# A change to a kernel

A Trainium2 kernel in Tile. Each change is traced through the code before it is run; then its result is given, and at the end why.

## The inputs

From the reference program:

~~~python
kernel_name = 'mk_decoder_preln_d1_seqx_r2_3ebc81'
~~~

The reference program's inputs, by name, type and shape:

~~~text
x: float32 [4, 2048, 512]
ctx_1024: float32 [4, 77, 512]
L0_attn_log_dt: float32 [64]
L0_attn_log_Lambda_real: float32 [64]
L0_attn_Lambda_imag: float32 [64]
L0_attn_V: complex64 [64, 64]
L0_attn_Vinv: complex64 [64, 64]
L0_xattn_Wq: float32 [512, 512]
L0_xattn_Wk: float32 [512, 512]
L0_xattn_Wv: float32 [512, 512]
L0_xattn_Wo: float32 [512, 512]
L0_ffn_W_exp: float32 [512, 2048]
L0_ffn_b_exp: float32 [2048]
L0_ffn_up_weights: float32 [11, 1024, 2, 2]
L0_ffn_up_bias: float32 [2048]
L0_ffn_down_weights: float32 [11, 1024, 2, 2]
L0_ffn_W_con: float32 [2048, 512]
L0_ffn_b_con: float32 [512]
L0_ffn_down_bias: float32 [512]
~~~

## The kernel

This version passes the check below.

~~~python
import math
from contextlib import ExitStack
import numpy as np
import concourse.bass as bass
import concourse.tile as tile
from concourse import mybir
from concourse.masks import make_identity
from concourse._compat import with_exitstack
F32 = mybir.dt.float32
I32 = mybir.dt.int32
AF = mybir.ActivationFunctionType
ALU = mybir.AluOpType
AX = mybir.AxisListType
P = 128
T, B, D = 4, 2048, 512
NS = 64
NK, NH, DH = 77, 16, 32
HID = 2048
NC = D // P
NB = HID // P
NU = B // P
HC = D + 1
LOW = 7
HIGH = 4
LN_EPS = 1e-5
MAGIC = 12582912.0
def _f32(v):
    return float(np.float32(v))
def _split(v, bits, n):
    out = []
    for _ in range(n - 1):
        m, e = math.frexp(v)
        s = math.ldexp(math.trunc(m * 2.0 ** bits), e - bits)
        out.append(s)
        v -= s
    return out + [_f32(v)]
def _exp(nc, pool, out, x, n):
    k = pool.tile([NS, n], F32, tag=f"exp_k{n}", name="exp_k")
    r = pool.tile([NS, n], F32, tag=f"exp_r{n}", name="exp_r")
    p = pool.tile([NS, n], F32, tag=f"exp_p{n}", name="exp_p")
    ki = pool.tile([NS, n], I32, tag=f"exp_i{n}", name="exp_i")
    nc.vector.tensor_scalar(k, x, 1.0 / math.log(2.0), MAGIC, ALU.mult, ALU.add)
    nc.vector.tensor_scalar(k, k, -MAGIC, None, ALU.add)
    nc.vector.tensor_scalar(k, k, -126.0, 127.0, ALU.max, ALU.min)
    hi, lo = _split(math.log(2.0), 12, 2)
    nc.vector.scalar_tensor_tensor(r, k, -hi, x, ALU.mult, ALU.add)
    nc.vector.scalar_tensor_tensor(r, k, -lo, r, ALU.mult, ALU.add)
    nc.vector.tensor_scalar(p, r, 1.0 / math.factorial(8), None, ALU.mult)
    for i in range(7, 0, -1):
        nc.vector.scalar_tensor_tensor(p, p, 1.0 / math.factorial(i), r, ALU.add, ALU.mult)
    nc.vector.tensor_scalar(k, k, 127.0, 8388608.0, ALU.add, ALU.mult)
    nc.vector.tensor_copy(ki, k)
    nc.vector.scalar_tensor_tensor(out, p, 1.0, ki.bitcast(F32), ALU.add, ALU.mult)
def _recurrence_taps(nc, pool, psum, ssm_vec, ssm_vt, ssm_vinv, gt):
    vec = pool.tile([NS, 3], F32, name="vec")
    vt = pool.tile([NS, 3, NS], F32, name="vt")
    pz = pool.tile([NS, 2, 2 * NS], F32, tag="pz", bufs=2, name="pz")
    nc.sync.dma_start(out=vec, in_=ssm_vec)
    nc.sync.dma_start(out=vt[:, 0:2, :], in_=ssm_vt)
    nc.sync.dma_start(out=pz, in_=ssm_vinv)
    e = pool.tile([NS, 2], F32, name="e")
    _exp(nc, pool, e, vec[:, 0:2], 2)
    dt = e[:, 0:1]
    th = pool.tile([NS, 2], F32, name="th")
    nc.vector.tensor_tensor(th[:, 0:1], e[:, 1:2], dt, ALU.mult)
    nc.vector.tensor_scalar(th[:, 0:1], th[:, 0:1], -1.0, None, ALU.mult)
    nc.vector.tensor_tensor(th[:, 1:2], vec[:, 2:3], dt, ALU.mult)
    mag = pool.tile([NS, 1], F32, name="mag")
    _exp(nc, pool, mag, th[:, 0:1], 1)
    k = pool.tile([NS, 1], F32, name="k")
    r = pool.tile([NS, 2], F32, name="r")
    nc.vector.tensor_scalar(k, th[:, 1:2], 0.5 / math.pi, MAGIC, ALU.mult, ALU.add)
    nc.vector.tensor_scalar(k, k, -MAGIC, None, ALU.add)
    prev = th[:, 1:2]
    for c in _split(2.0 * math.pi, 8, 5):
        nc.vector.scalar_tensor_tensor(r[:, 0:1], k, -c, prev, ALU.mult, ALU.add)
        prev = r[:, 0:1]
    nc.vector.tensor_scalar(r[:, 0:1], r[:, 0:1], -3.1415925, 3.1415925, ALU.max, ALU.min)
    nc.vector.tensor_scalar(r[:, 1:2], r[:, 0:1], 0.5, None, ALU.mult)
    sn = pool.tile([NS, 2], F32, name="sn")
    nc.scalar.activation(sn, r, AF.Sin)
    az = pool.tile([NS, 2], F32, name="az")
    nc.vector.tensor_tensor(az[:, 0:1], sn[:, 1:2], sn[:, 1:2], ALU.mult)
    nc.vector.tensor_scalar(az[:, 0:1], az[:, 0:1], -2.0, 1.0, ALU.mult, ALU.add)
    nc.vector.tensor_tensor(az[:, 0:1], az[:, 0:1], mag, ALU.mult)
    nc.vector.tensor_tensor(az[:, 1:2], sn[:, 0:1], mag, ALU.mult)
    nc.vector.tensor_scalar(vt[:, 2, :], vt[:, 1, :], -1.0, None, ALU.mult)
    nc.vector.tensor_scalar(pz, pz, dt, None, ALU.mult)
    nc.gpsimd.memset(gt, 0.0)
    for j in range(T):
        ps = psum.tile([P, 512], F32, tag="f", name="ps_g")
        nc.tensor.matmul(ps[:, 0:NS], lhsT=pz[:, 0, :], rhs=vt[:, 0, :], start=True, stop=False)
        nc.tensor.matmul(ps[:, 0:NS], lhsT=pz[:, 1, :], rhs=vt[:, 2, :], start=False, stop=True)
        for h in range(2):
            q = slice(h * NS, (h + 1) * NS)
            nc.vector.tensor_scalar(gt[q, j, q], ps[q, 0:NS], 2.0, None, ALU.mult)
        if j == T - 1:
            break
        rr = psum.tile([P, 512], F32, tag="f", name="ps_rr")[0:NS, 0 : 2 * NS]
        ri = psum.tile([P, 512], F32, tag="f", name="ps_ri")[0:NS, 0 : 2 * NS]
        nc.tensor.matmul(rr, lhsT=vt[:, 0, :], rhs=pz[:, 0, :], start=True, stop=False)
        nc.tensor.matmul(rr, lhsT=vt[:, 2, :], rhs=pz[:, 1, :], start=False, stop=True)
        nc.tensor.matmul(ri, lhsT=vt[:, 0, :], rhs=pz[:, 1, :], start=True, stop=False)
        nc.tensor.matmul(ri, lhsT=vt[:, 1, :], rhs=pz[:, 0, :], start=False, stop=True)
        nxt = pool.tile([NS, 2, 2 * NS], F32, tag="pz", bufs=2, name="pz_next")
        ti = pool.tile([NS, 2, 2 * NS], F32, tag="ti", name="ti")
        nc.vector.tensor_scalar(ti[:, 0, :], ri, az[:, 1:2], None, ALU.mult)
        nc.vector.scalar_tensor_tensor(nxt[:, 0, :], rr, az[:, 0:1], ti[:, 0, :], ALU.mult, ALU.subtract)
        nc.vector.tensor_scalar(ti[:, 1, :], rr, az[:, 1:2], None, ALU.mult)
        nc.vector.scalar_tensor_tensor(nxt[:, 1, :], ri, az[:, 0:1], ti[:, 1, :], ALU.mult, ALU.add)
        pz = nxt
def _keys_values(nc, psum, ctx_t, wk_t, wv_t, kbd, vsb, room):
    wk = room[:, 0, :].rearrange("p (c e) -> p c e", c=NC)
    wv = room[:, 1, :].rearrange("p (c e) -> p c e", c=NC)
    ct = room[:, 2, 0 : NC * T * NK].rearrange("p (c k) -> p c k", c=NC)
    nc.sync.dma_start(out=ct, in_=ctx_t.rearrange("(c p) k -> p c k", p=P))
    nc.sync.dma_start(out=wk, in_=wk_t.rearrange("(c p) e -> p c e", p=P))
    nc.sync.dma_start(out=wv, in_=wv_t.rearrange("(c p) e -> p c e", p=P))
    nc.gpsimd.memset(kbd, 0.0)
    for g in range(NC):
        ps = psum.tile([P, 512], F32, tag="h", name="ps_k")
        for c in range(NC):
            nc.tensor.matmul(ps[:, 0 : T * NK], lhsT=wk[:, c, g * P : (g + 1) * P], rhs=ct[:, c, :],
                             start=c == 0, stop=c == NC - 1)
        for j in range(4):
            q = slice(j * DH, (j + 1) * DH)
            nc.vector.tensor_copy(kbd[q, :, g, j * NK : (j + 1) * NK],
                                  ps[q, 0 : T * NK].rearrange("p (b k) -> p b k", b=T))
    for b in range(T):
        ps = psum.tile([P, 512], F32, tag="h", name="ps_v")
        for c in range(NC):
            nc.tensor.matmul(ps[0:NK, :], lhsT=ct[:, c, b * NK : (b + 1) * NK], rhs=wv[:, c, :],
                             start=c == 0, stop=c == NC - 1)
        nc.scalar.copy(vsb[:, b, :], ps[0:NK, :])
def _low_products(nc, low, transposed):
    e, off = low[:, 0 : 2 * NB], 2 * NB
    for s in range(1, LOW):
        n = 2 ** s
        w = low[:, off : off + NB * 2 * n]
        off += NB * 2 * n
        if transposed:
            v, old = w.rearrange("p (x c) -> p x c", c=2), e.unsqueeze(2).to_broadcast([P, NB * n, 2])
        else:
            v = w.rearrange("p (b r x) -> p b r x", b=NB, r=2)
            old = e.rearrange("p (b x) -> p b x", b=NB).unsqueeze(2).to_broadcast([P, NB, 2, n])
        nc.gpsimd.tensor_tensor(v, v, old, ALU.mult)
        e = w
    return e.rearrange("p (b x) -> p b x", b=NB)
def _high_products(nc, pool, high, by_end):
    e = None
    for q in range(HIGH):
        n = 2 ** q
        h = NB // (2 * n)
        new = pool.tile([P, NB, 2 * n], F32, tag=f"hp{q}", name=f"hp{q}")
        if by_end and q == HIGH - 1:
            v = new.rearrange("p (t l) (h f g) -> p h f g t l", h=h, f=2, t=2)
        else:
            v = new.rearrange("p (h f g) (t l) -> p h f g t l", h=h, f=2, t=2)
        for f in range(2):
            for to in range(2):
                c = high[:, q, :, 2 * to + f].rearrange("p (h l) -> p h l", h=h)
                if q == 0:
                    nc.gpsimd.tensor_copy(v[:, :, f, 0, to, :], c)
                    continue
                old = e.rearrange("p (h f g) l -> p h f g l", h=h, f=2)
                for i in range(h):
                    nc.gpsimd.tensor_tensor(v[:, i, f, :, to, :], old[:, i, f],
                                            c[:, i, :].unsqueeze(1).to_broadcast([P, n, n]), ALU.mult)
        e = new
    return e
def _regrouped(nc, pool, scratch, e, name):
    nc.sync.dma_start(out=scratch.rearrange("(b j) k -> j b k", j=P), in_=e)
    out = pool.tile([P, NB, NB], F32, tag="hp", bufs=2, name=name)
    nc.sync.dma_start(out=out, in_=scratch.rearrange("(p m) k -> p m k", m=NB))
    return out
def _prepare(nc, pool, banks, dram, ident, wexp_t, up_low, up_high, up_bias, dn_low, dn_high, wcon, wup, wdn, bias):
    sub = P // NB
    rows = dram.tile([HID, D], F32, name="rows_up")
    rows_dn = dram.tile([HID, D], F32, name="rows_dn")
    brow = dram.tile([2, HID], F32, name="brow")
    hscr = [dram.tile([HID, NB], F32, name=f"hscr{i}") for i in range(2)]
    t = wdn
    mask = pool.tile([P, sub], F32, name="mask")
    nc.vector.tensor_reduce(mask, ident.rearrange("p (b i) -> p i b", i=sub), AX.X, ALU.add)
    def evict(i, out, ps):
        if i % 2:
            nc.scalar.copy(out, ps)
        else:
            nc.vector.tensor_copy(out, ps)
    def diagonal(hp, m):
        bd = pool.tile([P, NB, sub], F32, tag="bd", bufs=3, name="bd")
        nc.gpsimd.tensor_tensor(bd, hp[:, m, :].unsqueeze(2).to_broadcast([P, NB, sub]),
                                mask.unsqueeze(1).to_broadcast([P, NB, sub]), ALU.mult)
        return bd.rearrange("p b i -> p (b i)")
    low = pool.tile([P, NB * 2 * (P - 1)], F32, tag="lowc", name="low_up")
    high = pool.tile([P, HIGH, NB // 2, 4], F32, tag="highc", bufs=2, name="high_up")
    ub = pool.tile([P, NB], F32, name="ub")
    b1 = pool.tile([P, NB], F32, name="b1")
    b2 = pool.tile([P, NB], F32, name="b2")
    nc.sync.dma_start(out=low, in_=up_low)
    nc.sync.dma_start(out=high, in_=up_high)
    nc.sync.dma_start(out=ub, in_=up_bias)
    src = wexp_t.rearrange("(b p) d -> p b d", p=P)
    nc.sync.dma_start(out=b1, in_=src[:, :, D])
    for i in range(4):
        nc.sync.dma_start(out=t[:, 4 * i : 4 * i + 4, :], in_=src[:, 4 * i : 4 * i + 4, 0:D])
    yield
    e = _low_products(nc, low, False)
    hp = _regrouped(nc, pool, hscr[0], _high_products(nc, pool, high, False), "hp_up")
    yield
    pb = banks()
    for b in range(NB):
        ps = banks()
        nc.tensor.matmul(ps, lhsT=e[:, b, :], rhs=t[:, b, :], start=True, stop=True)
        nc.tensor.matmul(pb[:, b : b + 1], lhsT=e[:, b, :], rhs=b1[:, b : b + 1], start=True, stop=True)
        evict(b, t[:, b, :], ps)
        nc.sync.dma_start(out=rows[b * P : (b + 1) * P, :], in_=t[:, b, :])
        if b % 4 == 3:
            yield
    nc.vector.tensor_copy(b1, pb[:, 0:NB])
    nc.sync.dma_start(out=brow[0, :].rearrange("(b p) -> p b", p=P), in_=b1)
    nc.sync.dma_start(out=b2, in_=brow[0, :].rearrange("(p m) -> p m", m=NB))
    back = rows.rearrange("(p m) d -> p m d", m=NB)
    for i in range(4):
        nc.sync.dma_start(out=t[:, 4 * i : 4 * i + 4, :], in_=back[:, 4 * i : 4 * i + 4, :])
    high = pool.tile([P, HIGH, NB // 2, 4], F32, tag="highc", bufs=2, name="high_dn")
    nc.sync.dma_start(out=high, in_=dn_high)
    yield
    hp_dn = _regrouped(nc, pool, hscr[1], _high_products(nc, pool, high, True), "hp_dn")
    low = pool.tile([P, NB * 2 * (P - 1)], F32, tag="lowc", name="low_dn")
    nc.sync.dma_start(out=low, in_=dn_low)
    e = _low_products(nc, low, True)
    yield
    pb = banks()
    for m in range(NB):
        bd = diagonal(hp, m)
        ps = banks().rearrange("p (c k) -> p c k", c=NC)
        for c in range(NC):
            nc.tensor.matmul(ps[:, c, :], lhsT=t[:, m, c * P : (c + 1) * P], rhs=bd, start=True, stop=True)
        nc.tensor.matmul(pb[:, m : m + 1], lhsT=bd, rhs=b2[:, m : m + 1], start=True, stop=True)
        evict(m, wup.rearrange("p c (k m) -> p m c k", m=NB)[:, m], ps)
        if m % 4 == 3:
            yield
    nc.vector.tensor_copy(b2, pb[:, 0:NB])
    nc.sync.dma_start(out=brow[1, :].rearrange("(p m) -> p m", m=NB), in_=b2)
    nc.sync.dma_start(out=b1, in_=brow[1, :].rearrange("(b p) -> p b", p=P))
    nc.vector.tensor_tensor(bias, b1, ub, ALU.add)
    src = wcon.rearrange("(p m) d -> p m d", m=NB)
    for i in range(4):
        nc.sync.dma_start(out=t[:, 4 * i : 4 * i + 4, :], in_=src[:, 4 * i : 4 * i + 4, :])
    yield
    for m in range(NB):
        ps = banks()
        nc.tensor.matmul(ps, lhsT=diagonal(hp_dn, m), rhs=t[:, m, :], start=True, stop=True)
        evict(m, t[:, m, :], ps)
        nc.sync.dma_start(out=rows_dn.rearrange("(p m) d -> p m d", m=NB)[:, m, :], in_=t[:, m, :])
        if m % 4 == 3:
            yield
    src = rows_dn.rearrange("(b p) d -> p b d", p=P)
    for i in range(4):
        nc.sync.dma_start(out=t[:, 4 * i : 4 * i + 4, :], in_=src[:, 4 * i : 4 * i + 4, :])
    yield
    for b in range(NB):
        ps = banks()
        nc.tensor.matmul(ps, lhsT=e[:, b, :], rhs=t[:, b, :], start=True, stop=True)
        evict(b, wdn[:, b, :], ps)
        if b % 4 == 3:
            yield
@with_exitstack
def kernel_body(ctx: ExitStack, tc: tile.TileContext, x, ctx_t, ssm_vec, ssm_vt, ssm_vinv, wq_t, wk_t, wv_t,
                        wo_t, wexp_t, up_low, up_high, up_bias, dn_low, dn_high, wcon, b_con, down_bias, out):
    nc = tc.nc
    const = ctx.enter_context(tc.tile_pool(name="const", bufs=1))
    xpool = ctx.enter_context(tc.tile_pool(name="x", bufs=2))
    work = ctx.enter_context(tc.tile_pool(name="work", bufs=2))
    small = ctx.enter_context(tc.tile_pool(name="small", bufs=2))
    dram = ctx.enter_context(tc.tile_pool(name="dram", bufs=1, space=bass.MemoryType.DRAM))
    psum = ctx.enter_context(tc.tile_pool(name="psum", bufs=2, space=bass.MemoryType.PSUM))
    psum_y = ctx.enter_context(tc.tile_pool(name="psum_y", bufs=1, space=bass.MemoryType.PSUM))
    ident = const.tile([P, P], F32, name="ident")
    gt = const.tile([P, T, P], F32, name="gt")
    kbd = const.tile([P, T, NC, 4 * NK], F32, name="kbd")
    vsb = const.tile([NK, T, D], F32, name="vsb")
    wq = const.tile([P, NC, D], F32, name="wq")
    wo = const.tile([P, NC, D], F32, name="wo")
    wup = const.tile([P, NC, HID], F32, name="wup")
    wdn = const.tile([P, NB, D], F32, name="wdn")
    hbias = const.tile([P, NB], F32, name="hbias")
    ybias = const.tile([P, D], F32, name="ybias")
    make_identity(nc, ident)
    def load_x(u):
        xt = xpool.tile([P, T, D], F32, tag="xt", name=f"xt{u}")
        nc.sync.dma_start(out=xt, in_=x[:, u * P : (u + 1) * P, :].rearrange("t p d -> p t d"))
        return xt
    def norm_stats(xt):
        st = small.tile([P, T, 6], F32, tag="st", name="st")
        mv = small.tile([P, T, 2], F32, tag="mv", name="mv")
        for t in range(T):
            nc.vector.bn_stats(st[:, t, :], xt[:, t, :])
            nc.vector.bn_aggr(mv[:, t, :], st[:, t, :])
        v = small.tile([P, T], F32, tag="v", name="v")
        vi = small.tile([P, T], I32, tag="vi", name="vi")
        y = small.tile([P, T], F32, tag="y", name="y")
        w = small.tile([P, T], F32, tag="w", name="w")
        nc.vector.tensor_scalar(v, mv[:, :, 1], LN_EPS, None, ALU.add)
        nc.vector.tensor_scalar(vi, v.bitcast(I32), 1, None, ALU.logical_shift_right)
        nc.vector.tensor_scalar(y.bitcast(I32), vi, -1.0, 1597463007.0, ALU.mult, ALU.add)
        nc.vector.tensor_scalar(v, v, -0.5, None, ALU.mult)
        for _ in range(3):
            nc.vector.tensor_tensor(w, y, v, ALU.mult)
            nc.vector.tensor_tensor(w, w, y, ALU.mult)
            nc.vector.scalar_tensor_tensor(y, w, 1.5, y, ALU.add, ALU.mult)
        return mv, y
    def norm_step(xt, mv, y, t, xnt):
        xn = work.tile([P, D], F32, tag="xn", name="xn")
        nc.vector.tensor_scalar(xn, xt[:, t, :], mv[:, t, 0:1], y[:, t : t + 1], ALU.subtract, ALU.mult)
        ps = psum.tile([P, NC, P], F32, tag="f", name="ps_t")
        for c in range(NC):
            nc.tensor.transpose(ps[:, c, :], xn[:, c * P : (c + 1) * P], ident)
        nc.scalar.copy(xnt[:, :, t, :], ps)
    def normed(xt, res):
        mv, y = norm_stats(xt)
        xnt = work.tile([P, NC, T, P], F32, tag="xnt", bufs=2, name="xnt")
        for t in range(T):
            norm_step(xt, mv, y, t, xnt)
            yield
        res.append(xnt)
    def front(u, xt, res):
        got = []
        yield from normed(xt, got)
        xnt = got.pop()
        for c in range(NC):
            ps = psum.tile([P, T, P], F32, tag="f", name="ps_s")
            for s in range(T):
                nc.tensor.matmul(ps[:, s:T, :], lhsT=xnt[:, c, s, :], rhs=gt[:, 0 : T - s, :],
                                 start=s == 0, stop=s == T - 1)
            xc = xt[:, :, c * P : (c + 1) * P]
            nc.vector.tensor_tensor(xc, ps, xc, ALU.add)
            yield
        yield from normed(xt, got)
        xnt = got.pop()
        qt = work.tile([P, NC, T, P], F32, tag="qt", bufs=1, name="qt")
        for g in range(NC):
            ps = psum.tile([P, T, P], F32, tag="f", name="ps_q")
            for c in range(NC):
                nc.tensor.matmul(ps, lhsT=wq[:, c, g * P : (g + 1) * P], rhs=xnt[:, c, :, :],
                                 start=c == 0, stop=c == NC - 1)
            nc.scalar.copy(qt[:, g, :, :], ps)
            yield
        probs = [None] * T
        for t in range(T + 1):
            if t < T:
                pr = work.tile([P, NH, NK], F32, tag="pr", name="pr")
                for g in range(NC):
                    ps = psum.tile([P, 512], F32, tag="f", name="ps_sc")
                    nc.tensor.matmul(ps[:, 0 : 4 * NK], lhsT=qt[:, g, t, :], rhs=kbd[:, t, g, :], start=True, stop=True)
                    sc = ps[:, 0 : 4 * NK].rearrange("p (j k) -> p j k", j=4)
                    mx = small.tile([P, 4], F32, tag="mx", bufs=4, name="mx")
                    pg = pr[:, 4 * g : 4 * g + 4, :]
                    nc.vector.tensor_reduce(mx, sc, AX.X, ALU.max)
                    nc.vector.tensor_tensor(pg, sc, mx.unsqueeze(2).to_broadcast([P, 4, NK]), ALU.subtract)
                    nc.scalar.activation(pg, pg, AF.Exp, scale=1.0 / math.sqrt(DH))
                sm = small.tile([P, NH], F32, tag="sm", name="sm")
                nc.vector.tensor_reduce(sm, pr, AX.X, ALU.add)
                nc.vector.reciprocal(sm, sm)
                nc.gpsimd.tensor_tensor(pr, pr, sm.unsqueeze(2).to_broadcast([P, NH, NK]), ALU.mult)
                probs[t] = pr
                yield
            if t == 0:
                continue
            pr, tt = probs[t - 1], t - 1
            po = psum.tile([P, NC, P], F32, tag="f", name="ps_o")
            for g in range(NC):
                pt_ps = psum.tile([P, 4, P], F32, tag="f", name="ps_pt")
                for j in range(4):
                    nc.tensor.transpose(pt_ps[0:NK, j, :], pr[:, 4 * g + j, :], ident)
                pt = work.tile([NK, 4, P], F32, tag="pt", bufs=3, name="pt")
                if g % 2:
                    nc.scalar.copy(pt, pt_ps[0:NK])
                else:
                    nc.vector.tensor_copy(pt, pt_ps[0:NK])
                for j in range(4):
                    h = 4 * g + j
                    nc.tensor.matmul(po[j * DH : (j + 1) * DH, g, :], lhsT=vsb[:, tt, h * DH : (h + 1) * DH],
                                     rhs=pt[:, j, :], start=True, stop=True, tile_position=(0, j * DH))
            ot = work.tile([P, NC, P], F32, tag="ot", name="ot")
            nc.vector.tensor_copy(ot, po)
            yield
            ps = psum.tile([P, D], F32, tag="f", name="ps_w")
            for g in range(NC):
                nc.tensor.matmul(ps, lhsT=ot[:, g, :], rhs=wo[:, g, :], start=g == 0, stop=g == NC - 1)
            nc.vector.tensor_tensor(xt[:, tt, :], ps, xt[:, tt, :], ALU.add)
            yield
        yield from normed(xt, got)
        nc.gpsimd.tensor_tensor(xt, xt, ybias.unsqueeze(1).to_broadcast([P, T, D]), ALU.add)
        res.append((u, xt, got.pop()))
    def feed_forward(u, xt, xnt, other):
        acc = [psum_y.tile([P, D], F32, tag=f"y{t}", name=f"ps_y{t}") for t in range(T)]
        def down(b, ht):
            for t in range(T):
                nc.tensor.matmul(acc[t], lhsT=ht[:, t, :], rhs=wdn[:, b, :], start=b == 0, stop=b == NB - 1)
        ht = None
        for b in range(NB):
            ps = psum.tile([P, T, P], F32, tag="h", name="ps_h")
            for c in range(NC):
                nc.tensor.matmul(ps, lhsT=wup[:, c, b * P : (b + 1) * P], rhs=xnt[:, c, :, :],
                                 start=c == 0, stop=c == NC - 1)
            if ht is not None:
                down(b - 1, ht)
            ht = ffn.tile([P, T, P], F32, tag="ht", bufs=3, name="ht")
            nc.scalar.activation(ht, ps, AF.Gelu, bias=hbias[:, b : b + 1])
            for _ in range(2):
                next(other, None)
        down(NB - 1, ht)
        for t in range(T):
            yo = ffn.tile([P, D], F32, tag="yo", name="yo")
            nc.vector.tensor_tensor(yo, acc[t], xt[:, t, :], ALU.add)
            nc.sync.dma_start(out=out[t, u * P : (u + 1) * P, :], in_=yo)
        for _ in other:
            pass
    turn = [0]
    def banks():
        turn[0] = (turn[0] + 1) % (T + 2)
        if turn[0] < T:
            return psum_y.tile([P, D], F32, tag=f"y{turn[0]}", name="ps_p")
        return psum.tile([P, D], F32, tag="h", name="ps_p")
    xts = {0: load_x(0)}
    ready = []
    with tc.tile_pool(name="prep", bufs=1) as pool:
        _recurrence_taps(nc, pool, psum, ssm_vec, ssm_vt, ssm_vinv, gt)
        prep = _prepare(nc, pool, banks, dram, ident, wexp_t, up_low, up_high, up_bias, dn_low, dn_high, wcon,
                        wup, wdn, hbias)
        next(prep)
        _keys_values(nc, psum, ctx_t, wk_t, wv_t, kbd, vsb, wup)
        nc.sync.dma_start(out=wq, in_=wq_t.rearrange("(c p) e -> p c e", p=P))
        nc.sync.dma_start(out=wo, in_=wo_t.rearrange("(c p) e -> p c e", p=P))
        db = pool.tile([P, D], F32, name="db")
        nc.sync.dma_start(out=ybias, in_=b_con.partition_broadcast(P))
        nc.sync.dma_start(out=db, in_=down_bias.partition_broadcast(P))
        nc.gpsimd.tensor_tensor(ybias, ybias, db, ALU.add)
        xts[1] = load_x(1)
        first = front(0, xts.pop(0), ready)
        for _ in prep:
            next(first, None)
        for _ in first:
            pass
    ffn = ctx.enter_context(tc.tile_pool(name="ffn", bufs=2))
    for u in range(NU):
        other = front(u + 1, xts.pop(u + 1), ready) if u + 1 < NU else iter(())
        feed_forward(*ready.pop(0), other)
        if u + 2 < NU:
            xts[u + 2] = load_x(u + 2)
def _low_coefs(w, transposed):
    part = np.arange(P)
    out = []
    order = range(LOW - 1, -1, -1) if transposed else range(LOW)
    for s in order:
        n = 2 ** s
        ws = w[s].reshape(NB, P // (2 * n), n, 2, 2)
        bit = (part >> s) & 1
        if transposed:
            got = ws[:, :, part & (n - 1)]
            got = got[:, :, part, bit]
            got = got.transpose(2, 0, 1, 3)
        else:
            got = ws[:, part >> (s + 1)]
            got = got.transpose(1, 4, 0, 3, 2)[part, bit]
        out.append(got.reshape(P, -1))
    return np.ascontiguousarray(np.concatenate(out, axis=1))
def _high_coefs(w):
    return np.ascontiguousarray(w[LOW:].reshape(HIGH, NB // 2, P, 4).transpose(2, 0, 1, 3))
def _layout(i):
    i = {k: np.asarray(v) for k, v in i.items()}
    v = np.ascontiguousarray(i["L0_attn_V"]).view(np.float32).reshape(NS, NS, 2)
    vinv = np.ascontiguousarray(i["L0_attn_Vinv"]).view(np.float32).reshape(NS, NS, 2).transpose(0, 2, 1)
    up, dn = i["L0_ffn_up_weights"], i["L0_ffn_down_weights"]
    arrays = {
        "x": i["x"],
        "ctx_t": i["ctx_1024"].transpose(2, 0, 1).reshape(D, T * NK),
        "ssm_vec": np.stack([i["L0_attn_log_dt"], i["L0_attn_log_Lambda_real"], i["L0_attn_Lambda_imag"]], axis=1),
        "ssm_vt": v.transpose(1, 2, 0),
        "ssm_vinv": np.concatenate([vinv, vinv], axis=2),
        "wq_t": i["L0_xattn_Wq"].T,
        "wk_t": i["L0_xattn_Wk"].T,
        "wv_t": i["L0_xattn_Wv"].T,
        "wo_t": i["L0_xattn_Wo"].T,
        "wexp_t": np.concatenate([i["L0_ffn_W_exp"].T, i["L0_ffn_b_exp"][:, None]], axis=1),
        "up_low": _low_coefs(up, False),
        "up_high": _high_coefs(up),
        "up_bias": i["L0_ffn_up_bias"].reshape(NB, P).T,
        "dn_low": _low_coefs(dn, True),
        "dn_high": _high_coefs(dn),
        "wcon": i["L0_ffn_W_con"],
        "b_con": i["L0_ffn_b_con"],
        "down_bias": i["L0_ffn_down_bias"],
    }
    return {k: np.ascontiguousarray(a) for k, a in arrays.items()}
def kernel(**inputs):
    import concourse.bacc as _bacc
    from concourse.bass_utils import run_bass_kernel_spmd as _run
    nc = _bacc.Bacc("TRN2", target_bir_lowering=False, num_devices=1)
    arrays, args = {}, []
    for name, a in _layout(inputs).items():
        arrays[f"in_{name}"] = a
        args.append(nc.dram_tensor(f"in_{name}", a.shape, mybir.dt.from_np(a.dtype), kind="ExternalInput").ap())
    args.append(nc.dram_tensor("out_0", (T, B, D), F32, kind="ExternalOutput").ap())
    with tile.TileContext(nc) as tc:
        kernel_body(tc, *args)
    r = _run(nc, [arrays], core_ids=[0])
    return r.results[0]["out_0"]
~~~

## The check

Each version is built for the chip and then run in the instruction-level simulator with its race detector on. The run must end, and the outputs must be finite and agree with the reference within bounds. A version can fail by a data race, a semaphore race, a deadlock, NaN or inf, wrong values, a read of memory that it has not written, or a refusal by the build. The simulator fills memory that was never written with NaN and refuses most reads of bytes that still belong to an earlier tile. Tile gives a tile its slot at its first write; tiles of one tag take their slots in the order in which the code first writes them, while other ready work may be reordered; a deadlock over slots is found when the kernel is built.

## Change 1, to the kernel above

~~~diff
--- before.py
+++ after.py
@@ -92,8 +92,9 @@
         nc.tensor.matmul(ps[:, 0:NS], lhsT=pz[:, 0, :], rhs=vt[:, 0, :], start=True, stop=False)
         nc.tensor.matmul(ps[:, 0:NS], lhsT=pz[:, 1, :], rhs=vt[:, 2, :], start=False, stop=True)
         for h in range(2):
-            q = slice(h * NS, (h + 1) * NS)
-            nc.vector.tensor_scalar(gt[q, j, q], ps[q, 0:NS], 2.0, None, ALU.mult)
+            if j + h < T:
+                q = slice(h * NS, (h + 1) * NS)
+                nc.vector.tensor_scalar(gt[q, j + h, :], ps[q, 0:NS], 2.0, None, ALU.mult)
         if j == T - 1:
             break
         rr = psum.tile([P, 512], F32, tag="f", name="ps_rr")[0:NS, 0 : 2 * NS]
@@ -188,7 +189,7 @@
         else:
             nc.vector.tensor_copy(out, ps)
     def diagonal(hp, m):
-        bd = pool.tile([P, NB, sub], F32, tag="bd", bufs=3, name="bd")
+        bd = pool.tile([P, NB, sub], F32, tag="bd", bufs=2, name="bd")
         nc.gpsimd.tensor_tensor(bd, hp[:, m, :].unsqueeze(2).to_broadcast([P, NB, sub]),
                                 mask.unsqueeze(1).to_broadcast([P, NB, sub]), ALU.mult)
         return bd.rearrange("p b i -> p (b i)")
@@ -278,7 +279,7 @@
     psum = ctx.enter_context(tc.tile_pool(name="psum", bufs=2, space=bass.MemoryType.PSUM))
     psum_y = ctx.enter_context(tc.tile_pool(name="psum_y", bufs=1, space=bass.MemoryType.PSUM))
     ident = const.tile([P, P], F32, name="ident")
-    gt = const.tile([P, T, P], F32, name="gt")
+    gt = const.tile([P, T, NS], F32, name="gt")
     kbd = const.tile([P, T, NC, 4 * NK], F32, name="kbd")
     vsb = const.tile([NK, T, D], F32, name="vsb")
     wq = const.tile([P, NC, D], F32, name="wq")
@@ -325,15 +326,33 @@
             norm_step(xt, mv, y, t, xnt)
             yield
         res.append(xnt)
+    def normed_pairs(xt, res):
+        mv, y = norm_stats(xt)
+        xpt = work.tile([P, T // 2, D // NS, P], F32, tag="xnt", bufs=2, name="xpt")
+        for i in range(T // 2):
+            xn = work.tile([P, D // NS, 2, NS], F32, tag="xp", bufs=1, name="xp")
+            for k in range(2):
+                t = 2 * i + k
+                nc.vector.tensor_scalar(xn[:, :, k, :], xt[:, t, :].rearrange("p (f n) -> p f n", n=NS),
+                                        mv[:, t, 0:1], y[:, t : t + 1], ALU.subtract, ALU.mult)
+            for h in range(2):
+                ps = psum.tile([P, NC, P], F32, tag="f", name="ps_t")
+                for f in range(NC):
+                    nc.tensor.transpose(ps[:, f, :], xn[:, NC * h + f, :, :].rearrange("p k n -> p (k n)"), ident)
+                nc.scalar.copy(xpt[:, i, NC * h : NC * h + NC, :], ps)
+            yield
+            yield
+        res.append(xpt)
     def front(u, xt, res):
         got = []
-        yield from normed(xt, got)
-        xnt = got.pop()
+        yield from normed_pairs(xt, got)
+        xpt = got.pop()
         for c in range(NC):
             ps = psum.tile([P, T, P], F32, tag="f", name="ps_s")
-            for s in range(T):
-                nc.tensor.matmul(ps[:, s:T, :], lhsT=xnt[:, c, s, :], rhs=gt[:, 0 : T - s, :],
-                                 start=s == 0, stop=s == T - 1)
+            for f in range(P // NS):
+                for i in range(T // 2):
+                    nc.tensor.matmul(ps[:, 2 * i : T, f * NS : (f + 1) * NS], lhsT=xpt[:, i, c * (P // NS) + f, :],
+                                     rhs=gt[:, 0 : T - 2 * i, :], start=i == 0, stop=i == T // 2 - 1)
             xc = xt[:, :, c * P : (c + 1) * P]
             nc.vector.tensor_tensor(xc, ps, xc, ALU.add)
             yield
@@ -434,7 +453,7 @@
         _keys_values(nc, psum, ctx_t, wk_t, wv_t, kbd, vsb, wup)
         nc.sync.dma_start(out=wq, in_=wq_t.rearrange("(c p) e -> p c e", p=P))
         nc.sync.dma_start(out=wo, in_=wo_t.rearrange("(c p) e -> p c e", p=P))
-        db = pool.tile([P, D], F32, name="db")
+        db = wup[:, 3, 0:D]
         nc.sync.dma_start(out=ybias, in_=b_con.partition_broadcast(P))
         nc.sync.dma_start(out=db, in_=down_bias.partition_broadcast(P))
         nc.gpsimd.tensor_tensor(ybias, ybias, db, ALU.add)
~~~

### Trace

1. The hunks in order.
 - Hunk 1: the writes into `gt` in `_recurrence_taps`; index `j + h`, guard `j + h < T`, full 64-column row.
 - Hunk 2: tag `bd` in pool `prep` goes from `bufs=3` to `bufs=2`.
 - Hunk 3: `gt` becomes `[P, T, NS]`.
 - Hunk 4: new `normed_pairs` (tag `xnt`, new tag `xp` with one slot, PSUM tag `f`), and `front` uses it with new matmul indices.
 - Hunk 5: `db` becomes `wup[:, 3, 0:D]` in place of its own tile.

2. Hunks 1 and 3, the taps. `nc.gpsimd.memset(gt, 0.0)` still covers the whole tile. At j=0, h=0 writes `gt[0:64, 0, :]` and h=1 writes `gt[64:128, 1, :]`. At j=2 the rows are 2 and 3. At j=3, h=1 is skipped by `j + h < T`. So the upper half holds G_{row-1}, with row 0 zero from the memset. Source and destination start on the same partition, 0 or 64. Every byte of `gt` is written before it is read.

3. Hunk 4, the layout. `xn` is `[P, 8, 2, 64]`; k selects time 2i+k. The slice `xn[:, NC * h + f, :, :]` is 128 contiguous elements, so its transpose has partition index k*64+n. It lands in `xpt[:, i, 4h+f, :]`. `front` reads block `c * 2 + f` and writes columns `f*64:(f+1)*64` of chunk c, which is feature block 2c+f. The blocks agree.

4. Are the sums right? For i=0, rhs is `gt[:, 0:4, :]` and out is `ps[:, 0:4, ...]`: output time r gets x[0]G_r + x[1]G_{r-1}. For i=1, rhs is `gt[:, 0:2, :]` and out is times 2 and 3: x[2]G_{r-2} + x[3]G_{r-3}, the last one zero at r=2. This is the same causal sum as before. Shapes are [128, 4, 64] and [128, 2, 64] on both sides.

5. Do the two groups in one bank harm each other? `ps` is 2048 bytes, one bank. The f=0 group runs i=0 (start) and i=1 (stop) before f=1 starts. The Trainium skill (PSUM page) says a first matmul clears written bits over the bank, not data. So f=1's start leaves the finished f=0 sums intact, and f=1's i=1 adds onto columns its own i=0 marked. This closes.

6. Slots in hunk 4. `xpt` is 2*8*128*4 = 8192 bytes, equal to the old `xnt`. `xp` has one slot: the i=1 write waits for the eight transposes of i=0, which are earlier and need only tag `f`, freed by `nc.scalar.copy`. There is no cycle. The yields per pass stay at four.

7. Hunk 5. `_keys_values` uses `room[:, 0]`, `room[:, 1]` and `room[:, 2, 0:1232]`. Row 3 is unused there. The DMA writes `db`, GpSimd reads it, and the evictions into `wup` come later in the code, so Tile orders them after the read. This closes.

8. Space while `prep` is open, in bytes per partition.
 - const: 512 + 1024 + 19712 + 3*8192 + 2*32768 + 64 + 2048 = 113472.
 - x: 16384.
 - work: 4096 + 16384 + 4096 + 8192 + 9856 + 6144 + 4096 = 52864.
 - small, with 32-byte padding: 768.
 - prep: taps 4352; `_prepare` 32 + 16256 + 1024 + 192 + 1024 + 1920 + 2048 = 22496.
 The total is 210336. The Trainium skill (SBUF page) gives 224 KiB less 16 KiB, which is about 208 KiB. It fits by about 2,500 on this sum.

9. Hunk 2, `bd`. Who holds a `bd` slot, and for how long? In the `wup` loop, `bd` of trip m is read by four matmuls into `ps = banks()` and by one into `pb[:, m : m + 1]`. It is released only after all five. `pb` is itself a `banks()` tile and stays live until `nc.vector.tensor_copy(b2, pb[:, 0:NB])`, after trip 15.

10. The slots of `banks()`. `turn` on call n is n mod 6; values 0 to 3 give tags `y0` to `y3` in `psum_y` with `bufs=1`, and 4 and 5 give tag `h`. The `rows` loop makes 17 calls: `pb` is call 1, then 16 trips. So the second `pb` is call 18, turn 0, tag `y0`. Trip m is call 19+m, turn (1+m) mod 6:
 - m=0..2: `y1`, `y2`, `y3`; m=3, 4: `h`.
 - m=5: `y0`, which `pb` holds.
 - m=6..8: `y1` to `y3`; m=9, 10: `h`.
 - m=11: `y0` again, queued behind m=5.
 - m=12..15: `y1`, `y2`, `y3`, `h`.

11. Does the first loop stall in the same way? There `pb` is `y1`, and trips 5 and 11 want `y1`. Its `pb` matmuls read only `e[:, b, :]` and `b1`, which need no rotating slot. They can run ahead through b=15, `pb` is copied out and released, and trip 5 proceeds. No `bd` takes part, so this loop closes.

12. The second loop by hand. Trip 5's four matmuls need `y0`, so they wait for the release of `pb`. That needs the `pb` matmuls of trips 6 to 15, each with its own `bd`. The `bd` of trip 5 stays held by its unissued matmuls even after its own `pb` column is done.
 - With three slots: trip 5 holds one, trip 11 a second, and trips 12 to 15 pass through the third. `pb` fills, is copied, and `y0` frees. Three is exactly enough.
 - With two slots: trip 5 holds one. Trips 6 to 10 pass through the other, since their banks are free to rotate. Trip 11 takes that slot and is stuck behind trip 5 on `y0`. Trip 12 then has no slot for its first write of `bd`.

13. Can anything break that cycle? Trip 12's `bd` waits for trip 5's or 11's. Those wait for `y0`; `y0` waits for the copy of `pb`; the copy waits for `pb[:, 12:13]`, which needs trip 12's `bd`. Reordering of ready work does not help, because all four are unready. First writes of tag `bd` follow code order, so trip 12 cannot be bypassed. `front` uses neither `bd` nor the `y` tags, and `_keys_values` uses only `h`.

14. The other user, `diagonal(hp_dn, m)`, has no long-lived `pb`, so two slots would suffice there.

15. Weighing. The new recurrence arithmetic, the PSUM groups, `db` in `wup` and the space sum close. The cut of `bd` to two slots closes a circular wait at trip 12 of the `wup` loop on every schedule. The forecast is a slot deadlock, found when the kernel is built.

Verdict before the run: it deadlocks (chance of passing: 4 in 100).

### Result

The version deadlocked.

~~~text
DeadlockException: Deadlock detected!
Tile xt2_2104 (needed by I-2105, InstDMACopy from kernel.py::294) is waiting for a slot of tag 'xt' of pool 'x' (bufs=2); all of that tag's slots are held by xt0_89, xt1_311.
Tile ps_p_625 (needed by I-626, InstMatmult from kernel.py::240) is waiting for a slot of tag 'y0' of pool 'psum_y' (bufs=1); all of that tag's slots are held by ps_p_571.
Tile bd_730 (needed by I-731, InstTensorTensor from kernel.py::193) is waiting for a slot of tag 'bd' (without tag= or offset=, a tile's tag is its name) of pool 'prep' (bufs=2); all of that tag's slots are held by bd_623, bd_713.
If the tiles on a line above must be live at the same time, raise bufs= for their tag or give some of them another tag.
  line 526, in kernel: with tile.TileContext(nc) as tc:
~~~

## Trying a fix

Step 12 found this fault. Tag `bd` (bufs=2) is held by bd_623 (trip 5) and bd_713 (trip 11), so bd_730 (trip 12) waits; ps_p_625 waits on `y0`, held by ps_p_571, the `pb`. Hunk 2 did this; a third `bd` slot is needed.

~~~diff
--- before.py
+++ after.py
@@ -190,5 +190,5 @@
             nc.vector.tensor_copy(out, ps)
     def diagonal(hp, m):
-        bd = pool.tile([P, NB, sub], F32, tag="bd", bufs=2, name="bd")
+        bd = pool.tile([P, NB, sub], F32, tag="bd", bufs=3, name="bd")
         nc.gpsimd.tensor_tensor(bd, hp[:, m, :].unsqueeze(2).to_broadcast([P, NB, sub]),
                                 mask.unsqueeze(1).to_broadcast([P, NB, sub]), ALU.mult)
~~~

With three slots, trips 5 and 11 hold two and trips 12 to 15 pass through the third, so `pb` fills, is copied and frees `y0`. The xt2_2104 line then clears as a consequence. The third slot adds 512 bytes: 210336 becomes 210848, under about 208 KiB. The recurrence arithmetic and `db` inside `wup` have not yet been run, and a fault there could have been hidden, but the recount finds none. Chance of passing: 93 in 100.

The patched version passed the check.

The run confirms that three `bd` slots break the circular wait, and that the remaining hunks pass together; none was tested alone, and the patched version was not run on a chip. The patch cures the fault and gives up the 512 bytes that hunk 2 saved. Another place to mend would be the `pb` matmuls: a loop of their own before the `ps` matmuls, at the price of sixteen more diagonals, untried.

## Why change 1 failed

The rule is that a tile keeps its slot until its last use, and first writes of one tag keep code order. The order rule comes from the check's text, the holding of slots from the message. A tile that feeds both a blocked matmul and a long-lived accumulator can therefore hold back the accumulator itself. Before the change, the third slot of `bd` protected the `wup` loop: the later trips passed through it while the other two were held.

On a chip. The build stops while the instructions are being ordered, so no program exists and nothing reaches a chip.

The trace in hindsight. The forecast was right. Steps 9, 10 and 12 decided it: the five readers of `bd`, the turn table that puts trips 5 and 11 on `y0`, and the count of slots. Step 13 rests on the stated rule that first writes of one tag follow code order. The patched version keeps the new recurrence taps, the two groups in one bank, the single-slot `xp` and `db` in `wup`, so those doubts are settled together for the simulator. With its third `bd` slot, step 8's sum becomes 210848 against about 208 KiB, and it built.

To carry over. When a change lowers `bufs` on a tag whose tiles feed both a rotating PSUM slot and a long-lived accumulator tile drawn from the same rotation, count how many trips wait for the slot that the accumulator holds. Each keeps one slot of the lowered tag, and one more is needed if a later trip must still write the accumulator.
